# Regrouping of the MoE router preparation on the Vector engine and of the cross-attention ScalarE tasks within their software-pipelined schedules

A Trainium2 kernel in raw Bass, reviewed for correctness before it was run.

## The reference

~~~python
import numpy as np
import jax
import jax.numpy as jnp
def _softmax(x, axis=-1):
    return jax.nn.softmax(x, axis=axis)
def _gelu(x):
    return jax.nn.gelu(x, approximate=True)
def _silu(x):
    return jax.nn.silu(x)
def _sigmoid(x):
    return jax.nn.sigmoid(x)
def _layernorm(x, axis=-1, eps=1e-05):
    m = jnp.mean(x, axis=axis, keepdims=True)
    v = jnp.var(x, axis=axis, keepdims=True)
    return (x - m) / jnp.sqrt(v + eps)
def _scatter_add(tgt, idx, src, axis=0):
    return tgt.at[idx].add(src)
def _segment_sum(src, seg, n):
    return jax.ops.segment_sum(src, seg, n)
kernel_name = 'mk_macaron_d2_jaxref_r8_36fe85'
def setup_inputs(seed: int=0):
    np.random.seed(seed)
    _w = jnp.asarray
    def _L0_attn_setup():
        import jax, jax.numpy as jnp
        import numpy as np
        H = 8
        SPARSITY = 0.1
        key = jax.random.key(seed)
        ks = jax.random.split(key, 16)
        B, S, D = (2, 256, 128)
        g2 = H * H
        std = 0.02
        inp = {'x': jax.random.normal(ks[0], (B, S, D), dtype=jnp.float32), 'Wq': jax.random.normal(ks[1], (D, D)) * std, 'bq': jnp.zeros((D,)), 'Wk': jax.random.normal(ks[2], (D, D)) * std, 'bk': jnp.zeros((D,)), 'Wv': jax.random.normal(ks[3], (D, D)) * std, 'bv': jnp.zeros((D,)), 'Wo': jax.random.normal(ks[4], (D, D)) * std, 'bo': jnp.zeros((D,)), 'Wd': jax.random.normal(ks[5], (g2, g2)) * std, 'bd': jnp.zeros((g2,)), 'Wg': jax.random.normal(ks[6], (g2, D)) * std, 'bg': jnp.zeros((g2,)), 'Wgp': jax.random.normal(ks[7], (D, g2)) * std, 'bgp': jnp.zeros((D,))}
        return inp
    _L0_attn_in = _L0_attn_setup()
    def _L0_ffn_setup():
        import jax, jax.numpy as jnp
        import numpy as np
        ALPHA = 1.702
        LIMIT = 9.0
        TOP_K = 2
        def swiglu(x):
            g, v = (x[..., 0::2], x[..., 1::2])
            g = jnp.clip(g, None, LIMIT)
            v = jnp.clip(v, -LIMIT, LIMIT)
            return g * jax.nn.sigmoid(ALPHA * g) * (v + 1)
        key = jax.random.key(seed)
        ks = jax.random.split(key, 6)
        B, L, D = (2, 256, 128)
        E, F = (8, 256)
        s_gate = 1.0 / np.sqrt(D)
        s1 = 1.0 / np.sqrt(D)
        s2 = 1.0 / np.sqrt(F)
        return {'x': jax.random.normal(ks[0], (B, L, D), dtype=jnp.float32), 'gate_w': jax.random.normal(ks[1], (D, E), dtype=jnp.float32) * s_gate, 'dense_1_w': jax.random.normal(ks[2], (E, 2 * F, D), dtype=jnp.float32) * s1, 'dense_1_b': jnp.zeros((E, 2 * F), dtype=jnp.float32), 'dense_2_w': jax.random.normal(ks[3], (E, D, F), dtype=jnp.float32) * s2, 'dense_2_b': jnp.zeros((E, D), dtype=jnp.float32)}
    _L0_ffn_in = _L0_ffn_setup()
    def _L1_attn_setup():
        import jax, jax.numpy as jnp
        import numpy as np
        D_MODEL = 128
        N_HEADS = 16
        D_KEYS = 64
        D_LLM = 128
        LN_EPS = 1e-12
        key = jax.random.key(seed)
        ks = jax.random.split(key, 14)
        B, L, S = (2, 256, 256)
        AH = N_HEADS * D_KEYS
        w = 0.02
        return {'target_embedding': jax.random.normal(ks[0], (B, L, D_MODEL), jnp.float32), 'source_embedding': jax.random.normal(ks[1], (S, D_LLM), jnp.float32), 'value_embedding': jax.random.normal(ks[2], (S, D_LLM), jnp.float32), 'Wq': jax.random.normal(ks[3], (D_MODEL, AH), jnp.float32) * w, 'bq': jnp.zeros((AH,), jnp.float32), 'Wk': jax.random.normal(ks[4], (D_LLM, AH), jnp.float32) * w, 'bk': jnp.zeros((AH,), jnp.float32), 'Wv': jax.random.normal(ks[5], (D_LLM, AH), jnp.float32) * w, 'bv': jnp.zeros((AH,), jnp.float32), 'Wo': jax.random.normal(ks[6], (AH, D_MODEL), jnp.float32) * w, 'bo': jnp.zeros((D_MODEL,), jnp.float32), 'ln_g': jnp.ones((D_MODEL,), jnp.float32), 'ln_b': jnp.zeros((D_MODEL,), jnp.float32)}
    _L1_attn_in = _L1_attn_setup()
    def _L1_ffn_setup():
        import jax, jax.numpy as jnp
        import numpy as np
        B, S, D, H, E, K = (4, 128, 128, 256, 8, 2)
        key = jax.random.key(seed)
        ks = jax.random.split(key, 5)
        s = 0.02
        return {'x': jax.random.normal(ks[0], (B, S, D), jnp.float32), 'W1': jax.random.normal(ks[1], (E, H, D), jnp.float32) * s, 'b1': jnp.zeros((E, H), jnp.float32), 'W2': jax.random.normal(ks[2], (E, D, H), jnp.float32) * s, 'b2': jnp.zeros((E, D), jnp.float32), 'Wg': jax.random.normal(ks[3], (E, D), jnp.float32) * s, 'bg': jnp.zeros((E,), jnp.float32)}
    _L1_ffn_in = _L1_ffn_setup()
    _d = {'L0_attn_x': _L0_attn_in['x'], 'L0_attn_Wq': _L0_attn_in['Wq'], 'L0_attn_bq': _L0_attn_in['bq'], 'L0_attn_Wk': _L0_attn_in['Wk'], 'L0_attn_bk': _L0_attn_in['bk'], 'L0_attn_Wv': _L0_attn_in['Wv'], 'L0_attn_bv': _L0_attn_in['bv'], 'L0_attn_Wo': _L0_attn_in['Wo'], 'L0_attn_bo': _L0_attn_in['bo'], 'L0_attn_Wd': _L0_attn_in['Wd'], 'L0_attn_bd': _L0_attn_in['bd'], 'L0_attn_Wg': _L0_attn_in['Wg'], 'L0_attn_bg': _L0_attn_in['bg'], 'L0_attn_Wgp': _L0_attn_in['Wgp'], 'L0_attn_bgp': _L0_attn_in['bgp'], 'L0_ffn_gate_w': _L0_ffn_in['gate_w'], 'L0_ffn_dense_1_w': _L0_ffn_in['dense_1_w'], 'L0_ffn_dense_1_b': _L0_ffn_in['dense_1_b'], 'L0_ffn_dense_2_w': _L0_ffn_in['dense_2_w'], 'L0_ffn_dense_2_b': _L0_ffn_in['dense_2_b'], 'L1_attn_source_embedding': _L1_attn_in['source_embedding'], 'L1_attn_value_embedding': _L1_attn_in['value_embedding'], 'L1_attn_Wq': _L1_attn_in['Wq'], 'L1_attn_bq': _L1_attn_in['bq'], 'L1_attn_Wk': _L1_attn_in['Wk'], 'L1_attn_bk': _L1_attn_in['bk'], 'L1_attn_Wv': _L1_attn_in['Wv'], 'L1_attn_bv': _L1_attn_in['bv'], 'L1_attn_Wo': _L1_attn_in['Wo'], 'L1_attn_bo': _L1_attn_in['bo'], 'L1_attn_ln_g': _L1_attn_in['ln_g'], 'L1_attn_ln_b': _L1_attn_in['ln_b'], 'L1_ffn_W1': _L1_ffn_in['W1'], 'L1_ffn_b1': _L1_ffn_in['b1'], 'L1_ffn_W2': _L1_ffn_in['W2'], 'L1_ffn_b2': _L1_ffn_in['b2'], 'L1_ffn_Wg': _L1_ffn_in['Wg'], 'L1_ffn_bg': _L1_ffn_in['bg']}
    _x0 = _d['L0_attn_x']
    _d['L0_attn_x'] = jax.random.normal(jax.random.fold_in(jax.random.key(seed), 1), (8, 256, 128), dtype=_x0.dtype)
    del _x0
    return _d
def reference(L0_attn_x, L0_attn_Wq, L0_attn_bq, L0_attn_Wk, L0_attn_bk, L0_attn_Wv, L0_attn_bv, L0_attn_Wo, L0_attn_bo, L0_attn_Wd, L0_attn_bd, L0_attn_Wg, L0_attn_bg, L0_attn_Wgp, L0_attn_bgp, L0_ffn_gate_w, L0_ffn_dense_1_w, L0_ffn_dense_1_b, L0_ffn_dense_2_w, L0_ffn_dense_2_b, L1_attn_source_embedding, L1_attn_value_embedding, L1_attn_Wq, L1_attn_bq, L1_attn_Wk, L1_attn_bk, L1_attn_Wv, L1_attn_bv, L1_attn_Wo, L1_attn_bo, L1_attn_ln_g, L1_attn_ln_b, L1_ffn_W1, L1_ffn_b1, L1_ffn_W2, L1_ffn_b2, L1_ffn_Wg, L1_ffn_bg):
    def _L0_attn_ref(x, Wq, bq, Wk, bk, Wv, bv, Wo, bo, Wd, bd, Wg, bg, Wgp, bgp):
        import jax, jax.numpy as jnp
        import numpy as np
        H = 8
        SPARSITY = 0.1
        B, S, D = x.shape
        Dh = D // H
        scale = Dh ** (-0.5)
        k = max(int(S * SPARSITY), 1)
        def heads(W, b):
            return (x @ W.T + b).reshape(B, S, H, Dh).transpose(0, 2, 1, 3)
        Q, K, V = (heads(Wq, bq), heads(Wk, bk), heads(Wv, bv))
        scores = jnp.einsum('bhqd,bhkd->bhqk', Q, K) * scale
        thr = jax.lax.top_k(scores, k)[0][..., k - 1:k]
        masked = jnp.where(scores >= thr, scores, -jnp.inf)
        probs = jax.nn.softmax(masked, axis=-1)
        attn = jnp.einsum('bhqk,bhkd->bhqd', probs, V)
        attn = attn.transpose(0, 2, 1, 3).reshape(B, S, D)
        g2 = H * H
        distilled = (attn.reshape(-1, g2) @ Wd.T + bd).reshape(B, S, D)
        gate = jax.nn.sigmoid(x.mean(axis=1) @ Wg.T + bg)
        gate = (gate @ Wgp.T + bgp)[:, None, :]
        mixed = gate * distilled + (1.0 - gate) * attn
        return mixed @ Wo.T + bo
    def _L0_ffn_ref(x, gate_w, dense_1_w, dense_1_b, dense_2_w, dense_2_b):
        import jax, jax.numpy as jnp
        import numpy as np
        ALPHA = 1.702
        LIMIT = 9.0
        TOP_K = 2
        def swiglu(x):
            g, v = (x[..., 0::2], x[..., 1::2])
            g = jnp.clip(g, None, LIMIT)
            v = jnp.clip(v, -LIMIT, LIMIT)
            return g * jax.nn.sigmoid(ALPHA * g) * (v + 1)
        B, L, D = x.shape
        xf = x.reshape(B * L, D)
        gate = xf @ gate_w
        weights, sel = jax.lax.top_k(gate, k=TOP_K)
        weights = jax.nn.softmax(weights, axis=-1)
        h = jnp.einsum('ecd,td->tec', dense_1_w, xf) + dense_1_b[None]
        h = swiglu(h)
        y = jnp.einsum('edf,tef->ted', dense_2_w, h) + dense_2_b[None]
        y_sel = jnp.take_along_axis(y, sel[:, :, None], axis=1)
        out = jnp.einsum('tkd,tk->td', y_sel, weights)
        return out.reshape(B, L, D)
    def _L1_attn_ref(target_embedding, source_embedding, value_embedding, Wq, bq, Wk, bk, Wv, bv, Wo, bo, ln_g, ln_b):
        import jax, jax.numpy as jnp
        import numpy as np
        D_MODEL = 128
        N_HEADS = 16
        D_KEYS = 64
        D_LLM = 128
        LN_EPS = 1e-12
        B, L, _ = target_embedding.shape
        S = source_embedding.shape[0]
        H, E = (N_HEADS, D_KEYS)
        q = (target_embedding @ Wq + bq).reshape(B, L, H, E)
        k = (source_embedding @ Wk + bk).reshape(S, H, E)
        v = (value_embedding @ Wv + bv).reshape(S, H, E)
        eq = jax.nn.elu(q)
        ek = jax.nn.elu(k)
        qn = eq / jnp.linalg.norm(eq, axis=-1, keepdims=True)
        kn = ek / jnp.linalg.norm(ek, axis=-1, keepdims=True)
        scores = jnp.einsum('blhe,she->bhls', qn, kn)
        scale = 1.0 / np.sqrt(E).astype(np.float32)
        A = jax.nn.softmax(scale * scores, axis=-1)
        ctx = jnp.einsum('bhls,she->blhe', A, v).reshape(B, L, H * E)
        h = ctx @ Wo + bo
        x = h + target_embedding
        mu = jnp.mean(x, axis=-1, keepdims=True)
        var = jnp.mean(jnp.square(x - mu), axis=-1, keepdims=True)
        return (x - mu) / jnp.sqrt(var + LN_EPS) * ln_g + ln_b
    def _L1_ffn_ref(x, W1, b1, W2, b2, Wg, bg):
        import jax, jax.numpy as jnp
        import numpy as np
        B, S, D, H, E, K = (4, 128, 128, 256, 8, 2)
        b, s, d = x.shape
        xt = x.reshape(-1, d)
        gate_logits = xt @ Wg.T + bg
        w, idx = jax.lax.top_k(gate_logits, K)
        w = jax.nn.softmax(w, axis=1)
        h = jax.nn.relu(jnp.einsum('td,ehd->eth', xt, W1) + b1[:, None, :])
        y = jnp.einsum('eth,eoh->eto', h, W2) + b2[:, None, :]
        comb = (jax.nn.one_hot(idx, E, dtype=xt.dtype) * w[..., None]).sum(axis=1)
        out = jnp.einsum('eto,te->to', y, comb)
        return out.reshape(b, s, d)
    x = L0_attn_x
    x = x + 0.5 * _L0_ffn_ref(_layernorm(x, axis=-1), L0_ffn_gate_w, L0_ffn_dense_1_w, L0_ffn_dense_1_b, L0_ffn_dense_2_w, L0_ffn_dense_2_b)
    x = x + _L0_attn_ref(_layernorm(x, axis=-1), L0_attn_Wq, L0_attn_bq, L0_attn_Wk, L0_attn_bk, L0_attn_Wv, L0_attn_bv, L0_attn_Wo, L0_attn_bo, L0_attn_Wd, L0_attn_bd, L0_attn_Wg, L0_attn_bg, L0_attn_Wgp, L0_attn_bgp)
    x = x + 0.5 * _L0_ffn_ref(_layernorm(x, axis=-1), L0_ffn_gate_w, L0_ffn_dense_1_w, L0_ffn_dense_1_b, L0_ffn_dense_2_w, L0_ffn_dense_2_b)
    x = x + 0.5 * _L1_ffn_ref(_layernorm(x, axis=-1), L1_ffn_W1, L1_ffn_b1, L1_ffn_W2, L1_ffn_b2, L1_ffn_Wg, L1_ffn_bg)
    x = x + _L1_attn_ref(_layernorm(x, axis=-1), L1_attn_source_embedding, L1_attn_value_embedding, L1_attn_Wq, L1_attn_bq, L1_attn_Wk, L1_attn_bk, L1_attn_Wv, L1_attn_bv, L1_attn_Wo, L1_attn_bo, L1_attn_ln_g, L1_attn_ln_b)
    x = x + 0.5 * _L1_ffn_ref(_layernorm(x, axis=-1), L1_ffn_W1, L1_ffn_b1, L1_ffn_W2, L1_ffn_b2, L1_ffn_Wg, L1_ffn_bg)
    return x
_drawn_inputs = setup_inputs
def setup_inputs(seed=0):
    import zlib
    import numpy as np
    out = dict(_drawn_inputs(seed))
    spreads = {'L0_attn_bq': (0.0, 0.385),
     'L0_attn_bk': (0.0, 2.0),
     'L0_attn_bv': (0.0, 0.1),
     'L0_attn_bo': (0.0, 0.1),
     'L0_attn_bd': (0.0, 0.8),
     'L0_attn_bg': (0.0, 0.8),
     'L0_attn_bgp': (0.0, 0.609),
     'L0_ffn_dense_1_b': (0.0, 0.1),
     'L0_ffn_dense_2_b': (0.0, 0.1),
     'L1_attn_bq': (0.0, 2.0),
     'L1_attn_bk': (0.0, 2.0),
     'L1_attn_bv': (0.0, 0.277),
     'L1_attn_bo': (0.0, 0.1),
     'L1_attn_ln_g': (1.0, 0.2),
     'L1_attn_ln_b': (0.0, 0.1),
     'L1_ffn_b1': (0.0, 0.8),
     'L1_ffn_b2': (0.0, 0.1),
     'L1_ffn_bg': (0.0, 0.1)}
    factors = {'L0_attn_Wd': 8.0,
     'L0_attn_Wg': 34.277,
     'L0_attn_Wgp': 5.929,
     'L1_attn_source_embedding': 64.0,
     'L1_attn_value_embedding': 8.0,
     'L1_attn_Wq': 64.0,
     'L1_attn_Wk': 64.0,
     'L1_attn_Wv': 8.0,
     'L1_ffn_W1': 2.848}
    for name, (base, spread) in spreads.items():
        noise = np.random.default_rng([zlib.crc32(name.encode()), seed]).standard_normal(out[name].shape)
        drawn = base * np.exp(spread * noise) if base else spread * noise
        out[name] = jnp.asarray(drawn.astype(out[name].dtype))
    for name, factor in factors.items():
        out[name] = (out[name] * factor).astype(out[name].dtype)
    return out
~~~

## The kernel before

This version passed the check below.

Parts that the change does not touch are left out, as marked.

~~~python
from contextlib import ExitStack
import numpy as np
import concourse.bass as bass
from concourse import mybir
P = 128
F32 = mybir.dt.float32
BF16 = mybir.dt.bfloat16
U32 = mybir.dt.uint32
ALU = mybir.AluOpType
ACT = mybir.ActivationFunctionType
B, S, D = 8, 256, 128
T = B * S
NT = T // P
CT = 4
CN = CT * P
NC = NT // CT
E = 8
NSTAGES = 6
PARTS = 3
AHEAD = 3
ALPHA, LIMIT = 1.702, 9.0
LN_EPS, LN_EPS2 = 1e-5, 1e-12
H0, DH0 = 8, 16
TOPK = max(int(S * 0.1), 1)
ROUNDS = -(-TOPK // 8)
H1, DH1 = 16, 64
FB = H1 // 2
# ... lines 28 to 42 left out
PKB, NB = fields(("identb", P), ("sel", E * P), ("blkT", FB // 2 * P))
# ... lines 44 to 60 left out
def build(nc, packed, packed_b, x_in, out):
    ctx = ExitStack()
    with ctx:
        def sb(name, cols, dt=F32, rows=P):
            return ctx.enter_context(nc.sbuf_tensor(name, [rows, cols], dt))
        def sem(name):
            return ctx.enter_context(nc.semaphore(name))
# ... lines 68 to 72 left out
        bank = [ctx.enter_context(nc.psum_tensor(f"bank{i}", [P, CN], F32)) for i in range(8)]
# ... lines 74 to 90 left out
        lgT = sb("lgT", CN, F32, E)
        small = {n: sb(n, c) for n, c in dict(lg=CT * E, mx=CT * 8, dif=CT, th=CT, idf=2 * CT, pw=2 * CT,
                                              eq=2 * CT * E, comb=CT * E, rest=CT * E).items()}
        midx = sb("midx", CT * 8, U32)
# ... lines 95 to 108 left out
        class Moe:
# ... lines 110 to 117 left out
            PREP_LINKS = 12
            def dve_norm(self, e, c):
                g = self.base + c
                if isinstance(c, int) and c == 0:
                    self.taken_over("dve", e)
                self.x_ready(e, c)
                for t in range(CT):
# ... lines 125 to 129 left out
                i.then_inc(self.ev["mv"], 1)
            def pool_rstd(self, e, c):
                g = self.base + c
                alone(e, self.ev["mv"], g + 1, s_const)
                e.tensor_scalar(rstd[:, CT:2 * CT], mv[:, 1:2 * CT:2], LN_EPS, None, ALU.add).then_inc(self.ev["ve"], 1)
                wait(e, self.ev["ve"], g + 1)
                e.tensor_tensor(rstd[:, 0:CT], rstd[:, CT:2 * CT], mhalf[:, 0:CT], ALU.pow).then_inc(self.ev["rstd"], 1)
            def dve_xn(self, e, c):
                g = self.base + c
                wait(e, self.ev["rstd"], g + 1)
# ... lines 140 to 143 left out
                i.then_inc(self.ev["xn"], 1)
            def pe_T(self, e, c):
                g = self.base + c
                wait(e, self.ev["xn"], g + 1)
                if isinstance(c, int) and c == 0:
                    self.taken_over("pe", e)
                for t in range(CT):
                    i = e.transpose(bank[0][:, t * P:t * P + P], xn[:, t * P:t * P + P], cst("ident"))
# ... lines 152 to 157 left out
                g = self.base + c
                wait(e, self.ev["xnT"], g + 1)
                e.matmul(bank[0][0:E, :], cst(self.k + "_gw"), xnT[:, bass.ds(c * CN, CN)],
                         start=True, stop=True).then_inc(self.ev["LT"], 1)
            def act_lgT(self, e, c):
                g = self.base + c
                wait(e, self.ev["LT"], g + 1)
                bias = cst(self.k + "_gb", rows=slice(0, E))
                e.activation(lgT[:, :], bank[0][0:E, :], ACT.Identity, bias=bias).then_inc(self.ev["lgT"], 1)
            def pe_LG(self, e, c):
                g = self.base + c
                alone(e, self.ev["lgT"], g + 1, s_const)
                for t in range(CT):
                    i = e.transpose(bank[0][:, t * E:t * E + E], lgT[:, t * P:t * P + P],
                                    cst("ident", 0, E, slice(0, E)))
                i.then_inc(self.ev["LG"], 1)
            def dve_top2(self, e, c):
                g = self.base + c
                m = small
                ch = self.ch = Chain(e, self.ev["dv"], g * self.PREP_LINKS, s_const)
                wait(e, self.ev["LG"], g + 1)
                ch(e.tensor_copy(m["lg"][:, :], bank[0][:, 0:CT * E]))
                for t in range(CT):
                    i = e.max(m["mx"][:, 8 * t:8 * t + 8], m["lg"][:, E * t:E * t + E])
                ch(i)
                mx = m["mx"][:, :].rearrange("p (t k) -> p t k", k=8)
                e.tensor_tensor(m["dif"][:, :], mx[:, :, 0], mx[:, :, 1], ALU.subtract).then_inc(self.ev["dif"], 1)
                for t in range(CT):
                    i = e.max_index(midx[:, 8 * t:8 * t + 8], m["mx"][:, 8 * t:8 * t + 8], m["lg"][:, E * t:E * t + E])
                ch(i)
            def act_th(self, e, c):
                g = self.base + c
                wait(e, self.ev["dif"], g + 1)
                e.activation(small["th"][:, :], small["dif"][:, :], ACT.Tanh, scale=0.5).then_inc(self.ev["th"], 1)
            def dve_comb(self, e, c):
                g = self.base + c
                m, ch = small, self.ch
                ids = midx[:, :].rearrange("p (t k) -> p t k", k=8)
                for k in range(2):
                    i = e.tensor_copy(m["idf"][:, k * CT:k * CT + CT], ids[:, :, k])
                ch(i)
                wait(e, self.ev["th"], g + 1)
                e.tensor_scalar(m["pw"][:, 0:CT], m["th"][:, :], 0.5, 0.5, ALU.mult, ALU.add)
                e.tensor_scalar(m["pw"][:, CT:2 * CT], m["th"][:, :], -0.5, 0.5, ALU.mult, ALU.add)
                def bc(a):
                    return a.unsqueeze(2).to_broadcast([P, 2 * CT, E])
                def wide(a):
                    return a.rearrange("p (k e) -> p k e", e=E)
                ch(e.tensor_tensor(wide(m["eq"][:, :]), wide(cst("iota")), bc(m["idf"][:, :]), ALU.is_equal))
                ch(e.tensor_tensor(wide(m["eq"][:, :]), wide(m["eq"][:, :]), bc(m["pw"][:, :]), ALU.mult))
                ch(e.tensor_tensor(m["comb"][:, :], m["eq"][:, 0:CT * E], m["eq"][:, CT * E:], ALU.add))
                part = comb3[:, :].rearrange("p (t k e) -> p t k e", k=PARTS, e=E)
                f = m["comb"][:, :].rearrange("p (t e) -> p t e", e=E)
                r = m["rest"][:, :].rearrange("p (t e) -> p t e", e=E)
                wait(e, self.ev["CT"], g)
                ch(e.tensor_copy(part[:, :, 0, :], f))
                ch(e.tensor_tensor(r, f, part[:, :, 0, :], ALU.subtract))
                ch(e.tensor_copy(part[:, :, 1, :], r))
                ch(e.tensor_tensor(r, r, part[:, :, 1, :], ALU.subtract))
                ch(e.tensor_copy(part[:, :, 2, :], r))
                e.sem_inc(self.ev["c3"], 1)
                assert ch.n == self.PREP_LINKS, ch.n
            def pe_CT(self, e, c):
                g = self.base + c
                wait(e, self.ev["c3"], g + 1)
                to = bank[0][:, :].bitcast(BF16)
                for t in range(CT):
                    i = e.transpose(to[0:PARTS * E, t * P:t * P + P], comb3[:, t * PARTS * E:(t + 1) * PARTS * E],
                                    cst("identb"))
                i.then_inc(self.ev["CT"], 1)
            def act_cT(self, e, c):
                g = self.base + c
                wait(e, self.ev["CT"], g + 1)
                e.activation(combT[:, bass.ds(c * CN, CN)], bank[0][:, :].bitcast(BF16)[0:PARTS * E, 0:CN],
                             ACT.Copy).then_inc(self.ev["cT"], 1)
            HOOKS = dict(
                dve={0: dve_norm, 1: dve_xn, 6: dve_top2, 8: dve_comb},
                pool={0: pool_rstd},
                pe={2: pe_T, 4: pe_LT, 5: pe_LG, 11: pe_CT},
                act={2: act_xnT, 4: act_lgT, 7: act_th, 11: act_cT})
            def hooks(self, which, e, u, c, nxt):
                if self.beside:
                    self.beside(which, e, u)
                if nxt is not None and u in self.HOOKS[which]:
                    self.HOOKS[which][u](self, e, nxt)
            def first(self, which, e, pos):
                if pos in self.HOOKS[which]:
                    self.HOOKS[which][pos](self, e, 0)
            def before(self, c, u, k):
                return (self.base + c) * 2 * E + (u - k if u < AHEAD else max(u - k, 0))
            def pe_first(self, e, c, u):
                g = self.base + c
                if u == 0:
                    wait(e, self.ev["xnT"], g + 1)
                wait(e, self.ev["s2"] if self.glu else self.ev["sg"], self.before(c, u, 1))
                xc = xnT[:, bass.ds(c * CN, CN)]
                if self.glu:
                    if u % 4 == 0:
                        e.wait_ge(s_w[u // 4], 16)
                    for s in range(2):
                        w = (u % 4 * 2 + s) * P
                        i = e.matmul(bank[4 + 2 * s + u % 2][:, :], cst(f"m0_w1{u // 4}", w, w + P), xc, start=True, stop=True)
                else:
                    i = e.matmul(bank[4 + u % 2][:, :], cst("m1_w1", u * P, u * P + P), xc, start=True, stop=True)
                i.then_inc(self.ev["h"], 1)
            def pe_comb(self, e, c, x_):
                if x_ == 0:
                    alone(e, self.ev["cT"], self.base + c + 1, s_const)
                alone(e, self.ev["s2"], self.before(c, 2 * x_, 2), s_const)
                e.matmul(bank[2 + x_ % 2][:, :], cst("sel", x_ * P, x_ * P + P, slice(0, PARTS * E)),
                         combT[:, bass.ds(c * CN, CN)], start=True, stop=True).then_inc(self.ev["cb"], 1)
            def pe_second(self, e, c, u):
                g = self.base + c
                if u == 0:
                    alone(e, self.ev["ye"], g, s_const)
                    for k in range(PARTS):
                        e.matmul(bank[1][:, :], b2p[self.k][:, k * D:k * D + D], combT[:, bass.ds(c * CN, CN)],
                                 start=k == 0, stop=False)
                wait(e, self.hbuf, g * 2 * E + u + 1)
                w2 = cst(f"m0_w2{u // 4}", u % 4 * D, u % 4 * D + D) if self.glu else cst("m1_w2", u * D, u * D + D)
                e.matmul(bank[1][:, :], w2, hb[:, (u % 4) * CN:(u % 4 + 1) * CN],
                         start=False, stop=u == 2 * E - 1).then_inc(self.ev["y"], 1)
            def act_unit(self, e, c, u):
                wait(e, self.ev["h"], (self.base + c) * 2 * E + u + 1)
                wait(e, self.ev["s2"], self.before(c, u, 1))
                o = sg[:, (u % 2) * CN:(u % 2 + 1) * CN]
                if self.glu:
                    i = e.activation(o, bank[4 + u % 2][:, :], ACT.Silu, bias=b1s[:, u:u + 1], scale=ALPHA)
# ... lines 286 to 315 left out
            def start(self, which, e):
                if which == "pe":
                    for u in range(AHEAD):
                        self.pe_both(e, 0, u)
                    self.pe_second(e, 0, 0)
                for u in range(AHEAD):
                    if which == "act":
                        self.act_unit(e, 0, u)
                    elif which == "dve":
                        self.dve_unit(e, 0, u, (0, u - 1, False) if u else None)
            def pe_both(self, e, c, u):
# ... lines 327 to 329 left out
            def pe_chunk(self, e, c, nxt):
                g = self.base + c
                second = [(c, u) for u in range(1, 2 * E)] + [(nxt, 0)]
                for n, at in enumerate(self.rotated(c, nxt)):
                    if at is not None:
                        self.pe_both(e, *at)
                    if self.beside:
                        self.beside("pe", e, n - 0.5)
                    if second[n][0] is not None:
                        self.pe_second(e, *second[n])
                    self.hooks("pe", e, n, c, nxt)
                wait(e, self.ev["ye"], g + 1)
                if nxt is None:
# ... lines 343 to 346 left out
            def act_chunk(self, e, c, nxt):
                g = self.base + c
                for n, at in enumerate(self.rotated(c, nxt)):
                    if n == 2 * E - 1:
                        wait(e, self.ev["y"], (g + 1) * 2 * E)
                        wait(e, self.ev["yt"], g)
                        e.activation(yT[:, :], bank[1][:, :], ACT.Copy).then_inc(self.ev["ye"], 1)
                    if self.beside:
                        self.beside("act", e, n - 0.5)
                    if at is not None:
                        self.act_unit(e, *at)
                    self.hooks("act", e, n, c, nxt)
            def dve_chunk(self, e, c, nxt):
                g = self.base + c
                last = (c, AHEAD - 1, False)
                for n, at in enumerate(self.rotated(c, nxt)):
                    self.hooks("dve", e, n, c, nxt)
                    if at is not None:
                        self.dve_unit(e, *at, last)
                        last = at
                    if self.beside:
                        self.beside("dve", e, n + 0.5)
                if self.glu and nxt is None:
                    self.dve_h(e, *last)
# ... lines 371 to 374 left out
            def pool_chunk(self, e, c, nxt):
                for u in range(2 * E):
                    self.hooks("pool", e, u, c, nxt)
                    if self.beside:
                        self.beside("pool", e, u + 0.5)
            def run(self, which, e, start, ahead, bank0_free):
                self.beside, self.bank0_free = None, bank0_free
                start(which, e)
                self.start(which, e)
                chunk = dict(pe=self.pe_chunk, act=self.act_chunk, dve=self.dve_chunk, pool=self.pool_chunk)[which]
                if self is m1a:
                    self.beside = a1.keys
                    chunk(e, 0, 1)
                    self.beside = None
                with e.Fori(1 if self is m1a else 0, NC - 1) as c:
                    chunk(e, c, c + 1)
                self.beside = ahead
                chunk(e, NC - 1, None)
        class Sparse:
            PAIRS = H0 // 2
            STEPS = 2 * PAIRS
            TK = 2 * (2 * ROUNDS - 1)
            SCALE = DH0 ** -0.5
            def __init__(self, name, x_ready):
                self.x_ready = x_ready
                self.ev = events(name, ("st", "mv", "ve", "rstd", "xn", "T", "xT", "q", "qe", "k", "ke", "V", "Ve", "th", "gs", "gp",
                          "gate", "S", "c", "tk", "nm", "e", "mk", "p", "PT", "pT", "PV", "den", "nrm", "aT", "aTe",
                          "ds", "mi", "mx", "o", "x"))
            def dve_norm(self, e, b, p):
                self.x_ready(e, b, p)
                for t in range(2):
# ... lines 406 to 410 left out
                i.then_inc(self.ev["mv"], 1)
            def pool_rstd(self, e, b, p):
                alone(e, self.ev["mv"], b + 1, s_const)
                e.tensor_scalar(rstd[:, CT:CT + 2], mv[:, 1:4:2], LN_EPS, None, ALU.add).then_inc(self.ev["ve"], 1)
                wait(e, self.ev["ve"], b + 1)
                e.tensor_tensor(rstd[:, 0:2], rstd[:, CT:CT + 2], mhalf[:, 0:2], ALU.pow).then_inc(self.ev["rstd"], 1)
            def dve_xn(self, e, b, p):
                wait(e, self.ev["rstd"], b + 1)
                wait(e, self.ev["T"], b)
# ... lines 420 to 422 left out
                i.then_inc(self.ev["xn"], 1)
            def pe_T(self, e, b, p):
                wait(e, self.ev["xn"], b + 1)
                wait(e, self.ev["gate"], b)
                for t in range(2):
                    i = e.transpose(bank[0][:, t * P:t * P + P], xn[:, t * P:t * P + P], cst("ident"))
                i.then_inc(self.ev["T"], 1)
            def act_xT(self, e, b, p):
                wait(e, self.ev["T"], b + 1)
                e.activation(axT[:, :], bank[0][:, 0:S], ACT.Copy, accum_out=xsum[:, :]).then_inc(self.ev["xT"], 1)
# ... lines 433 to 559 left out
            def pe_PV(self, e, A, a):
                p, g, m = a // self.STEPS % 2, a // self.PAIRS % 2, a % self.PAIRS
                W = DH0 + 1
# ... lines 563 to 574 left out
            def dve_nrm(self, e, b, g):
                W = DH0 + 1
# ... lines 577 to 616 left out
            TASKS = dict(
                dve=((0, dve_norm, 1), (1, dve_xn, 1), (6, dve_Ve, 1), (6, dve_mix, -1), (7, dve_x, -1)),
                pool=((0, pool_rstd, 1),),
                pe=((1, pe_T, 1), (2, pe_q, 1), (3, pe_k, 1), (4, pe_V, 1), (6, pe_gp, 1),
                    (3, pe_aT, -1), (4, pe_ds, -1)),
                act=((1, act_xT, 1), (2, act_qe, 1), (3, act_ke, 1), (4, act_th, 1), (3, act_aT, -1)))
            def tasks(self, which, e, b, a, first, final):
                r, p = a % self.STEPS, a // self.STEPS % 2
# ... lines 625 to 627 left out
            def step(self, which, e, b, a, first=False, final=False):
                r = a % self.STEPS
                A = b * self.STEPS + r
# ... lines 631 to 635 left out
                def call(f, n):
                    if at(n) is not None:
                        f(e, *at(n))
                if which == "pe":
                    call(self.pe_S, 2)
                    if r == 6 and not first:
                        self.pe_o(e, b - 1, 0)
                    call(self.pe_PT, -1)
                    call(self.pe_PV, -2)
                elif which == "act":
                    call(self.act_e, 0)
                    call(self.act_c, 2)
                    call(self.act_pT, -1)
                elif which == "pool":
                    self.tasks(which, e, b, a, first, final)
                    call(self.pool_sel, 0)
                else:
# ... lines 653 to 659 left out
                    call(self.dve_topk, 0)
                if which in ("pe", "act"):
                    self.tasks(which, e, b, a, first, final)
                if final:
                    self.ahead(which, e, 2 * r)
                    self.ahead(which, e, 2 * r + 1)
            def first(self, which, e, pos):
                if pos == 2:
                    e.wait_ge(s_const, 3)
                for r, task, to in self.TASKS[which]:
                    if to > 0 and pos == 2 * r + 1:
                        task(self, e, 0, 0)
                if which == "dve" and pos == 15:
                    self.dve_gate(e, 0, 0)
            def run(self, which, e, start, ahead, bank0_free):
                start(which, e)
                self.ahead = ahead
                for A in range(2):
                    if which == "pe":
                        self.pe_S(e, A, A)
                    if which == "act":
                        self.act_c(e, A, A)
                N_ = self.STEPS
# ... lines 683 to 689 left out
                if which == "pe":
                    A = B * N_
# ... lines 692 to 694 left out
                    self.pe_aT(e, B - 1, 1), self.pe_ds(e, B - 1, 1), self.pe_o(e, B - 1, 1)
                elif which == "act":
                    self.act_pT(e, B * N_ - 1, 2 * N_ - 1)
                    self.act_aT(e, B - 1, 1)
                elif which == "dve":
                    self.dve_nrm(e, B - 1, 1), self.dve_mix(e, B - 1, 1), self.dve_x(e, B - 1, 1)
        class Unit:
# ... lines 702 to 710 left out
        class Cross:
            G = FB // 2
            base = 0
            def __init__(self, name, x_ready):
                self.x_ready = x_ready
                self.ev = events(name, ("st", "mv", "ve", "rstd", "xn", "T", "xT", "q", "rr", "mn", "ex", "eq", "sq", "ss", "sse", "ri", "sp", "rT",
                          "rp", "rb", "qn", "S", "e", "PV", "de", "den", "nrm", "O", "z", "z2", "st2", "mv2", "ve2",
                          "rstd2", "x", "V", "Ve", "keep"))
            def dve_norm(self, e, c):
                self.x_ready(e, c)
                for t in range(CT):
# ... lines 722 to 726 left out
                i.then_inc(self.ev["mv"], 1)
            def pool_rstd(self, e, c):
                alone(e, self.ev["mv"], c + 1, s_const)
                e.tensor_scalar(rstd[:, CT:2 * CT], mv[:, 1:2 * CT:2], LN_EPS, None, ALU.add).then_inc(self.ev["ve"], 1)
                wait(e, self.ev["ve"], c + 1)
                e.tensor_tensor(rstd[:, 0:CT], rstd[:, CT:2 * CT], mhalf[:, 0:CT], ALU.pow).then_inc(self.ev["rstd"], 1)
            def dve_xn(self, e, c):
                wait(e, self.ev["rstd"], c + 1)
                wait(e, self.ev["T"], c)
# ... lines 736 to 739 left out
                i.then_inc(self.ev["xn"], 1)
            def pe_T(self, e, c):
                wait(e, self.ev["xn"], c + 1)
                wait(e, self.ev["xT"], c)
                for t in range(CT):
                    i = e.transpose(bank[0][:, t * P:t * P + P], xn[:, t * P:t * P + P], cst("ident"))
                i.then_inc(self.ev["T"], 1)
            def act_xT(self, e, c):
                wait(e, self.ev["T"], c + 1)
                e.activation(xnT[:, bass.ds(c * CN, CN)], bank[0][:, :], ACT.Copy).then_inc(self.ev["xT"], 1)
# ... lines 750 to 760 left out
            def act_relu(self, e, u, f):
                F = f + self.G * u.g
# ... lines 763 to 766 left out
            def dve_min(self, e, u, f):
                F = f + self.G * u.g
# ... lines 769 to 884 left out
            def pe_O(self, e, c, f):
                if f == 0:
                    wait(e, self.ev["z"], c)
                    e.matmul(bank[1][:, :], cst("ones", rows=slice(0, 1)), cst("a1_bo", rows=slice(0, 1)), start=True, stop=False)
                wait(e, self.ev["nrm"], FB * c + f + 1)
                for q in range(CT):
                    i = e.matmul(bank[1][:, q * P:q * P + P], ctxb[:, (f % 2) * CN + q * P:(f % 2) * CN + q * P + P],
                                 cst("a1_wo", f * P, f * P + P), start=False, stop=f == FB - 1 and q == CT - 1)
                i.then_inc(self.ev["O"], 1)
            def dve_tail(self, e, c):
                wait(e, self.ev["O"], FB * c + FB)
                wait(e, self.ev["keep"], c + 1)
                wait(e, self.ev["x"], c)
                e.tensor_tensor(z[:, :], bank[1][:, :], tkeep[:, :], ALU.add).then_inc(self.ev["z"], 1)
                alone(e, self.ev["z"], c + 1, s_const)
                for t in range(CT):
                    i = e.bn_stats(stats2[:, 6 * t:6 * t + 6], z[:, t * P:t * P + P])
                i.then_inc(self.ev["st2"], 1)
                alone(e, self.ev["st2"], c + 1, s_const)
                for t in range(CT):
                    i = e.bn_aggr(mv2[:, 2 * t:2 * t + 2], stats2[:, 6 * t:6 * t + 6])
                i.then_inc(self.ev["mv2"], 1)
            def pool_end(self, e, c):
                zz = z[:, :].rearrange("p (q d) -> p q d", q=CT)
                def row(name):
                    return cst(name).unsqueeze(1).to_broadcast([P, CT, D])
                ch = Chain(e, self.ev["z2"], c * 4, s_const)
                alone(e, self.ev["rstd2"], c + 1, s_const)
                for t in range(CT):
                    i = e.tensor_scalar(z[:, t * P:t * P + P], z[:, t * P:t * P + P], mv2[:, 2 * t:2 * t + 1], rstd2[:, t:t + 1],
                                        ALU.subtract, ALU.mult)
                ch(i)
                ch(e.tensor_tensor(zz, zz, row("a1_g"), ALU.mult))
                ch(e.tensor_tensor(zz, zz, row("a1_b"), ALU.add))
                xc = x[:, bass.ds(c * CN, CN)]
                ch(e.tensor_tensor(xc, xc, z[:, :], ALU.add))
                e.sem_inc(self.ev["x"], 1)
            def pool_keep(self, e, c):
                alone(e, self.ev["xn"], c + 1, s_const)
                alone(e, self.ev["z"], c, s_const)
                e.tensor_copy(tkeep[:, :], xn[:, :]).then_inc(self.ev["keep"], 1)
            def pool_tail(self, e, c):
                alone(e, self.ev["mv2"], c + 1, s_const)
                e.tensor_scalar(rstd2[:, CT:2 * CT], mv2[:, 1:2 * CT:2], LN_EPS2, None, ALU.add).then_inc(self.ev["ve2"], 1)
                wait(e, self.ev["ve2"], c + 1)
                e.tensor_tensor(rstd2[:, 0:CT], rstd2[:, CT:2 * CT], mhalf[:, 0:CT], ALU.pow).then_inc(self.ev["rstd2"], 1)
            UNIT = dict(
                pe=each_block(pe_q, 0) + [(2, pe_ss, 0), (2, pe_ss, 1), (3, pe_ss, 2), (4, pe_ss, 3), (6, pe_rT)] + each_block(pe_rb, 7, 0),
                act=[(7, act_rT), (5, act_sse)] + each_block(act_ex, 1) + each_block(act_relu, 0) + each_block(act_sq, 1),
                dve=[(6, dve_split)] + each_block(dve_elu, 1) + each_block(dve_min, 0) + each_block(dve_qn, 7, 0),
                pool=[(5, pool_ri)])
            NORM = dict(pe=[(5, pe_T)], act=[(5, act_xT)], dve=[(3, dve_norm), (4, dve_xn)], pool=[(3, pool_rstd)])
            def unit(self, which, e, u, k, of=slice(None)):
                for at, task, *f in [t for t in self.UNIT[which] if t[0] == k][of]:
                    task(self, e, u, *f)
            def norm(self, which, e, c, k):
                for at, task in self.NORM[which]:
                    if at == k:
                        task(self, e, c)
            def step(self, which, e, c, h, nxt, last=None):
                half, k = h // 8, h % 8
                u = Unit(nxt if half else c, 1 - half) if half == 0 or nxt is not None else None
                def beside(of=slice(None)):
                    if u is not None:
                        self.unit(which, e, u, k, of)
                if which == "pe":
                    if k < 7:
                        self.pe_S(e, c, h + 1)
                        if k < 4:
                            beside(slice(0, 1))
                        self.pe_PV(e, c, h)
                        if h == 1 and last is not None:
                            self.pe_O(e, last, FB - 1)
                        beside(slice(1 if k < 4 else 0, None))
                    else:
                        self.pe_PV(e, c, h)
                        beside(slice(0, 2))
                        if half == 0:
                            self.pe_S(e, c, h + 1)
                        elif nxt is not None:
                            self.pe_S(e, nxt, 0)
                        beside(slice(2, None))
                    if h % 2 == 0 and h > 2:
                        self.pe_O(e, c, h // 2 - 2)
                    elif h == 0 and last is not None:
                        self.pe_O(e, last, FB - 2)
                elif which == "act":
                    self.act_e(e, c, h)
                    if k == 5:
                        beside()
                    if h > 0:
                        self.act_cp(e, c, h - 1)
                    elif last is not None:
                        self.act_cp(e, last, H1 - 1)
                    if k != 5:
                        beside()
                elif which == "dve":
                    n = 1 if 0 < k < 7 else 0
                    pair = (c, h // 2 - 1) if h > 0 else (last, FB - 1)
                    beside(slice(0, n))
                    if h % 2 == 0 and pair[0] is not None:
                        self.dve_rec(e, *pair)
                    beside(slice(n, None))
                    if h % 2 == 0 and pair[0] is not None:
                        self.dve_nrm(e, *pair)
                    if h == 2 and last is not None:
                        self.dve_tail(e, last)
                else:
                    beside()
                if half == 0 and nxt is not None:
                    self.norm(which, e, nxt, k)
                if half == 1 and nxt is None:
                    self.ahead(which, e, 2 * k)
                    self.ahead(which, e, 2 * k + 1)
            def chunk(self, which, e, c, nxt):
                if which == "pool":
                    self.pool_keep(e, c)
                for h in range(3, H1):
                    self.step(which, e, c, h, nxt)
                if nxt is not None:
                    for h in range(3):
                        self.step(which, e, nxt, h, None, last=c)
                elif which == "pe":
                    self.pe_O(e, c, FB - 2)
                    self.pe_O(e, c, FB - 1)
                elif which == "act":
                    self.act_cp(e, c, H1 - 1)
                elif which == "dve":
                    self.dve_rec(e, c, FB - 1)
                    self.dve_nrm(e, c, FB - 1)
                    self.dve_tail(e, c)
                if which == "pool":
                    self.pool_tail(e, c)
                    self.pool_end(e, c)
            def keys(self, which, e, pos):
                for n in (0, 1) if pos == 0 else (2, 3) if pos == 1 else ():
                    if which == "pe":
                        self.pe_V(e, n)
                    elif which == "dve":
                        self.dve_V(e, n)
                if pos == 1 and which in ("pe", "act"):
                    wait(e, self.ev["Ve"], 4)
                n = int(2 * (pos - 1.5))
                if 0 <= n < 28 and n % 14 % 2 == 0 or n in (13, 27):
                    self.unit(which, e, Unit(None, n // 14), 7 if n % 14 == 13 else n % 14 // 2)
            def first(self, which, e, pos):
                if pos == 0 and which == "dve":
                    wait(e, ms["T"], m1a.base + NC)
                for k in range(8):
                    if pos == k - 3:
                        self.norm(which, e, 0, k)
                    if pos == 3 + 1.5 * k:
                        self.unit(which, e, Unit(0, 0), k)
            def run(self, which, e, start, ahead, bank0_free):
                start(which, e)
                self.ahead = ahead
                if which == "pe":
                    self.pe_S(e, 0, 0)
                for h in range(3):
                    self.step(which, e, 0, h, None)
                with e.Fori(0, NC - 1) as c:
                    self.chunk(which, e, c, c + 1)
                self.chunk(which, e, NC - 1, None)
        kn = sb("kn", FB * S)
        qn = sb("qn", FB * CN)
        exb = sb("exb", 2 * CN)
        rrb, sqb = vb, s2b
        ssb = sb("ssb", CT * FB)
        rib = sb("rib", CT * FB)
        rp3 = sb("rp3", CT * PARTS * FB, BF16)
        rp = sb("rp", CN, BF16, PARTS * FB)
        VO = sb("VO", 2 * FB * 3 * DH1)
        AT = hb
        sS = sb("sS", 4 * 2 * S)
        ctxb, denb = sS[:, 0:2 * CN], sS[:, 2 * CN:4 * CN]
        tkeep = sb("tkeep", CN)
        z = yT
        stats2 = sb("stats2", CT * 6)
        mv2 = sb("mv2", CT * 2)
        rstd2 = sb("rstd2", 2 * CT)
        axT = sb("axT", S)
        xsum = sb("xsum", 1)
        qT = [sb(f"qT{n}", 2 * S) for n in range(2)]
        kT = [sb(f"kT{n}", 2 * S) for n in range(2)]
        V0 = [sb(f"V0{n}", 2 * H0 * (DH0 + 1)) for n in range(2)]
        gsm = sb("gsm", 2, F32, 64)
        bgh = sb("bgh", 1, F32, 64)
        gate = [sb(f"gate{n}", 2) for n in range(2)]
        wk, msk = sg[:, 0:2 * S], vb[:, 0:2 * S]
        m8s = sb("m8s", 4 * 8 * ROUNDS)
        negm = sb("negm", 4)
        eS, pS, pT = hb[:, 0:4 * S], hb[:, 4 * S:8 * S], qn[:, 0:4 * S]
        rden = sb("rden", H0)
        attn, aT, mixt, mix = (s2b[:, n * S:n * S + S] for n in range(4))
        SILU_MAX = float(ALPHA * LIMIT / (1.0 + np.exp(-ALPHA * LIMIT)))
        b1s = sb("b1s", 2 * E)
        b1v = sb("b1v", 2 * E)
        b2p = {k: sb("b2p_" + k, PARTS * D, BF16, PARTS * E) for k in ("m0", "m1")}
        b2r = sb("b2r", D)
        def setup_dve(e):
            ch = Chain(e, s_setup, 0, s_const)
            e.memset(mhalf[:, :], -0.5).then_inc(s_const, 1)
            e.wait_ge(s_ld[0], 16)
# ... lines 1088 to 1114 left out
        def a0_done(which, e):
            wait(e, a0.ev["gate"] if which == "pe" else a0.ev["T"], B)
        def a1_done(which, e):
            if which == "pe":
                wait(e, a1.ev["xT"], NC)
            else:
# ... lines 1121 to 1136 left out
        def run_all(which, e):
            for n, stage in enumerate(stages):
                def start(which, e, n=n):
# ... lines 1140 to 1146 left out
                    elif stage is m1a:
                        wait(e, ms["hb"], stage.base * 2 * E)
                    elif which != "pool":
                        wait(e, stages[n - 1].ev["x"], stages[n - 1].base + NC)
                def ahead(which, e, pos, n=n):
                    if n == 0 and which == "dve" and pos == 0:
                        setup_late(e)
                    if n + 1 < len(stages):
# ... lines 1155 to 1181 left out
        def _(e):
# ... lines 1183 to 1185 left out
            e.wait_ge(s_const, 1)
            run_all("pool", e)
        @block.scalar
        def _(e):
            e.wait_ge(s_start, 1)
            e.wait_ge(s_const, 2)
            run_all("act", e)
        @block.vector
        def _(e):
            e.wait_ge(s_start, 1)
            setup_dve(e)
            run_all("dve", e)
        @block.tensor
        def _(e):
# ... lines 1200 to 1202 left out
            e.wait_ge(s_const, 2)
            run_all("pe", e)
def pack(names, n, parts):
    a = np.zeros((P, n), np.float32)
# ... lines 1207 to 1210 left out
def kernel(**inputs):
# ... lines 1212 to 1266 left out
    def arg(name, a):
        arrays[name] = np.ascontiguousarray(a)
        return nc.dram_tensor(name, a.shape, mybir.dt.from_np(a.dtype), kind="ExternalInput").ap()
# ... lines 1270 to 1273 left out
    out = nc.dram_tensor("out", (B, S, D), F32, kind="ExternalOutput").ap()
# ... lines 1275 to 1278 left out
~~~

## The change

The change spreads latency-sensitive side work more evenly through the pipelined stages. The Vector engine's long combine-weight task is cut in two: the top-2 weights are still built at position 8, and the three-way bf16 split into `comb3` moves to position 9, so one expert unit runs between the halves. In cross-attention, ScalarE evacuates the transposed input one step later (`act_xT` at 6), and every step now runs the context copy before the side tasks. `first` runs all norm tasks of a position before the unit tasks, because `act_xT` now shares position 3 with the first unit.

~~~diff
--- before.py
+++ after.py
@@ -205,8 +205,11 @@
                     return a.rearrange("p (k e) -> p k e", e=E)
                 ch(e.tensor_tensor(wide(m["eq"][:, :]), wide(cst("iota")), bc(m["idf"][:, :]), ALU.is_equal))
                 ch(e.tensor_tensor(wide(m["eq"][:, :]), wide(m["eq"][:, :]), bc(m["pw"][:, :]), ALU.mult))
                 ch(e.tensor_tensor(m["comb"][:, :], m["eq"][:, 0:CT * E], m["eq"][:, CT * E:], ALU.add))
+            def dve_parts(self, e, c):
+                g = self.base + c
+                m, ch = small, self.ch
                 part = comb3[:, :].rearrange("p (t k e) -> p t k e", k=PARTS, e=E)
                 f = m["comb"][:, :].rearrange("p (t e) -> p t e", e=E)
                 r = m["rest"][:, :].rearrange("p (t e) -> p t e", e=E)
                 wait(e, self.ev["CT"], g)
@@ -230,9 +233,9 @@
                 wait(e, self.ev["CT"], g + 1)
                 e.activation(combT[:, bass.ds(c * CN, CN)], bank[0][:, :].bitcast(BF16)[0:PARTS * E, 0:CN],
                              ACT.Copy).then_inc(self.ev["cT"], 1)
             HOOKS = dict(
-                dve={0: dve_norm, 1: dve_xn, 6: dve_top2, 8: dve_comb},
+                dve={0: dve_norm, 1: dve_xn, 6: dve_top2, 8: dve_comb, 9: dve_parts},
                 pool={0: pool_rstd},
                 pe={2: pe_T, 4: pe_LT, 5: pe_LG, 11: pe_CT},
                 act={2: act_xnT, 4: act_lgT, 7: act_th, 11: act_cT})
             def hooks(self, which, e, u, c, nxt):
@@ -932,9 +935,9 @@
                 pe=each_block(pe_q, 0) + [(2, pe_ss, 0), (2, pe_ss, 1), (3, pe_ss, 2), (4, pe_ss, 3), (6, pe_rT)] + each_block(pe_rb, 7, 0),
                 act=[(7, act_rT), (5, act_sse)] + each_block(act_ex, 1) + each_block(act_relu, 0) + each_block(act_sq, 1),
                 dve=[(6, dve_split)] + each_block(dve_elu, 1) + each_block(dve_min, 0) + each_block(dve_qn, 7, 0),
                 pool=[(5, pool_ri)])
-            NORM = dict(pe=[(5, pe_T)], act=[(5, act_xT)], dve=[(3, dve_norm), (4, dve_xn)], pool=[(3, pool_rstd)])
+            NORM = dict(pe=[(5, pe_T)], act=[(6, act_xT)], dve=[(3, dve_norm), (4, dve_xn)], pool=[(3, pool_rstd)])
             def unit(self, which, e, u, k, of=slice(None)):
                 for at, task, *f in [t for t in self.UNIT[which] if t[0] == k][of]:
                     task(self, e, u, *f)
             def norm(self, which, e, c, k):
@@ -969,16 +972,13 @@
                     elif h == 0 and last is not None:
                         self.pe_O(e, last, FB - 2)
                 elif which == "act":
                     self.act_e(e, c, h)
-                    if k == 5:
-                        beside()
                     if h > 0:
                         self.act_cp(e, c, h - 1)
                     elif last is not None:
                         self.act_cp(e, last, H1 - 1)
-                    if k != 5:
-                        beside()
+                    beside()
                 elif which == "dve":
                     n = 1 if 0 < k < 7 else 0
                     pair = (c, h // 2 - 1) if h > 0 else (last, FB - 1)
                     beside(slice(0, n))
@@ -1032,8 +1032,9 @@
                     wait(e, ms["T"], m1a.base + NC)
                 for k in range(8):
                     if pos == k - 3:
                         self.norm(which, e, 0, k)
+                for k in range(8):
                     if pos == 3 + 1.5 * k:
                         self.unit(which, e, Unit(0, 0), k)
             def run(self, which, e, start, ahead, bank0_free):
                 start(which, e)
~~~

## The check

The check is the build for the chip, then a run in the instruction-level simulator with its race detector on. The run must end, and the outputs must be finite and agree with the reference within bounds. The ways it can end:

A. it passes
B. a data race: two accesses to the same memory (SBUF, PSUM or DRAM) that nothing orders, a PSUM bank conflict among them
C. a semaphore race: a wait that different increments can meet, or an increment or clear that is not ordered with a wait and can change what the wait sees
D. deadlock or hang: instructions wait on each other for ever, whether the build finds the cycle, the simulator stops, or the run times out
E. NaN or inf turns up in an output or on the way
F. wrong values: finite, but they differ from the reference by more than the check allows
G. a read of memory that was never written or still holds another tile's data, or an access out of bounds
H. the build refuses the kernel: no space, an operand or instruction that the hardware rules do not allow, or a check of the builder such as low-precision accumulation
I. the chip stops the program with an error

## The review, before the run

**Cross, bank 0.** This is the riskiest place.
- `pe_T` writes all 512 columns of `bank[0]` at PE step 5, and `act_xT` now reads them at ACT step 6, after `act_e(6)` and `act_cp(5)`.
- Rewriting is guarded by `wait(e, self.ev["xT"], c)` in `pe_T`. The next stage's handover uses `wait(e, a1.ev["xT"], NC)`. Both are tied to the event, not to a step.
- A guard that held only through program order could break here. PE step 6 runs `pe_PV`, which consumes `act_e(6)`, and then `pe_rT`. Formerly `act_e(6)` followed `act_xT` on ScalarE; now it precedes it. If `pe_rT` wrote bank 0 without its own `xT` wait, that would be a race.
- The bank of `pe_rT` is in the omitted lines. Two things speak against bank 0. `a1_done` names `xT` as the event that frees it. The key units also run beside m1a, whose router preparation owns bank 0.
- `ss` cannot be in bank 0: `pe_T` at step 5 waits for no `sse`, and the earlier version passed.

**Consumers of `xnT`.**
- For the next chunk, `pe_q` starts at h=8, two steps after `act_xT` at h=6.
- For chunk 0, `act_xT` falls at position 6−3=3, the position of unit step 0 (3+1.5·0).
- In the old single loop, k=0 would have run the unit before k=6 ran the norm. `act_relu` would then have waited for a `q` that needs `xT`, a cycle. The two separate loops put `act_xT` first.
- Walk of position 3 in m1a's last chunk: ScalarE finishes unit 6, whose `h` PE issues in `pe_both` at n=3. It then takes T (PE position 2, after DVE position 1) and gives `xT`. PE proceeds to `pe_q`, then ACT and DVE read q. No back edge.
- An `xT` wait in `pe_q` must already exist. The old order, ACT position 2 against PE position 3, had no other link.

**Trip counts of `xT`.** There is one increment from `first` (chunk 0) and one at h=6 of each of the NC−1 loop trips. The last chunk has `nxt` None and runs no norm. The total is NC=4, as `a1_done` expects. The calls with h<3 also pass `nxt` None, so nothing is doubled.

**The step-5 swap.**
- `act_cp(h-1)` needs PV of step h−1, which PE issues before `pe_ss(3)` of that step.
- For h=13, the context buffer of pair 6 was last read by `pe_O(c,4)` at PE step 12, fed by `dve_nrm` at DVE step 10.
- None of these waits for `sse` of this step. The chain `sse` → `pool_ri` (5) → `dve_split` (6) → `pe_rT` (6) stays forward.

**`dve_parts`.**
- It takes `self.ch` from the same traced pass (`dve_top2` at 6, `dve_comb` at 8, parts at 9), so the symbolic `g` matches.
- Links: 2 in top2, 4 in comb, 5 in parts plus the idf copy as written. More exactly, top2 gives lg, max and max_index (3), comb gives idf, eq, eq, comb (4), and parts gives 5. The total is 12, equal to `PREP_LINKS`, and the assert moved with the end.
- `comb` is written under a chain link before parts reads it. Expert units lie between, and in m1a the keys task at 8.5 (unit 1, step 0). `dve_split` falls at 7.5 and 14.5, outside the window, so scratch sharing there would not matter.
- `wait(e, self.ev["CT"], g)` still protects `comb3`, and `c3` is still incremented once per chunk.
- `pe_CT` stays at 11, after DVE position 9. DVE's extra unit between needs only PE and ACT work from n≤8.
- When Sparse or Cross runs `first`, positions 8 and 9 are called back to back, which is the old order.

**Remaining points.** Shapes, dtypes and arithmetic are unchanged. No new memory, operand form or table function appears, and every buffer is written before its read as before.

**Least trust:** the hidden bank of `pe_rT` relative to the later `act_xT`.

Chances: A 87%, B 6%, C 1%, D 4%, E 0.5%, F 0.5%, G 0.5%, H 0.5%, I 0%.
Forecast: A.

## The result

The version passed the check.

## An earlier try

An earlier version of this change deadlocked:

~~~text
DeadlockException: Deadlock detected!
simulate(): machine quiescent with 5 timeline(s) still parked — deadlock:
  core 0 I-2057: parked on SemWait { wait: SyncWait { sync_type: semaphore, id: 184, ant_name: Some("a1_q"), wait_mode: sem_ge_imm, wait_value: Some(10), wait_reg: None }, receive_overhead_ns: 4 }
  core 0 I-6544: parked on SemWait { wait: SyncWait { sync_type: semaphore, id: 185, ant_name: Some("a1_rr"), wait_mode: sem_ge_imm, wait_value: Some(10), wait_reg: None }, receive_overhead_ns: 11 }
  core 0 I-65: parked on SemWait { wait: SyncWait { sync_type: semaphore, id: 139, ant_name: Some("moe_x"), wait_mode: sem_ge_imm, wait_value: Some(17), wait_reg: None }, receive_overhead_ns: 0 }
  core 0 I-824: parked on SemWait { wait: SyncWait { sync_type: semaphore, id: 191, ant_name: Some("a1_sse"), wait_mode: sem_ge_imm, wait_value: Some(4), wait_reg: None }, receive_overhead_ns: 8 }
  core 0 I-9199: parked on SemWait { wait: SyncWait { sync_type: semaphore, id: 183, ant_name: Some("a1_xT"), wait_mode: sem_ge_imm, wait_value: Some(2), wait_reg: None }, receive_overhead_ns: 12 }
  Core 0: ACT waits for PE, PE waits for ACT.
[cut]
~~~

From that version to this one:

~~~diff
--- before.py
+++ after.py
@@ -1027,18 +1027,19 @@
                 n = int(2 * (pos - 1.5))
                 if 0 <= n < 28 and n % 14 % 2 == 0 or n in (13, 27):
                     self.unit(which, e, Unit(None, n // 14), 7 if n % 14 == 13 else n % 14 // 2)
             def first(self, which, e, pos):
                 if pos == 0 and which == "dve":
                     wait(e, ms["T"], m1a.base + NC)
                 for k in range(8):
                     if pos == k - 3:
                         self.norm(which, e, 0, k)
+                for k in range(8):
                     if pos == 3 + 1.5 * k:
                         self.unit(which, e, Unit(0, 0), k)
             def run(self, which, e, start, ahead, bank0_free):
                 start(which, e)
                 self.ahead = ahead
                 if which == "pe":
                     self.pe_S(e, 0, 0)
                 for h in range(3):
                     self.step(which, e, 0, h, None)
~~~

## Which parts matter

Each of these was run through the same check:

- the change without its part at lines 234 to 234 (from `dve={0: dve_norm, 1: dve_xn, 6: dve_top2, 8: dve_comb},`) of the kernel before: deadlocked ("DeadlockException: Deadlock detected! / simulate(): machine quiescent with 20 timeline(s) still parked — deadlock: /   core 0 I-10420: parked on DeviceAcquire { device: Engine { engine: Activation, component: WAIT_STAGE }, role: OTHER, parts: DeviceParts { mask: 65535, mode: 0 } }")
- the change without its part at lines 936 to 936 (from `NORM = dict(pe=[(5, pe_T)], act=[(5, act_xT)], dve=[(3, dve_norm), (4,`) of the kernel before: passed the check

## Why

**Position 3 of `first` in cross-attention.** This is the place that decided between passing and hanging. `norm` runs step k at position k − 3, and `unit` runs step k at position 3 + 1.5·k. With `act=[(6, act_xT)]`, `act_xT` falls at 6 − 3 = 3, and unit step 0 falls at 3 as well. Before the change `act_xT` was at position 2, so the two never met.

The earlier try had one loop over k for both tests. At position 3, k = 0 ran the unit before k = 6 ran the norm. In ScalarE's code order that put `act_relu` of the first query unit ahead of `act_xT`. On the Tensor engine `pe_T` comes at position 2 and `pe_q` at position 3.

`act_relu` waits for the q that `pe_q` produces. `pe_q` waits for the `xT` that `act_xT` would give, and `act_xT` stood behind `act_relu` in the same queue. The tool's text agrees: waits parked on `a1_q` and `a1_xT`, and "ACT waits for PE, PE waits for ACT."

The counts fit too, if the omitted `wait` helper adds one. `a1_xT` ≥ 2 is then chunk 0. `a1_q` ≥ 10 is the ninth block, the first after two key units of four blocks each.

The only difference from that try is the added second `for k in range(8):`. It runs every norm task of a position before any unit task, so `act_xT` precedes `act_relu`. Position 3 is the only clash: norm positions end at 7 − 3 = 4, and unit positions below 6 are 3 and 4.5. Moving `act_xT` to step 7 would put it at position 4, behind unit step 0, and should bring the cycle back even with two loops (not run).

**`act_xT` at step 6 in the loop.** In the steady state it runs at h = 6 for the next chunk, and that chunk's first query unit starts at h = 8. In the printed code, `bank[0]` is written again after `wait(e, self.ev["xT"], c)` in `pe_T`, or after `wait(e, a1.ev["xT"], NC)` at the handover. Both follow the event and not the step. `xT` gets one increment from `first` and one in each of the NC − 1 = 3 trips, so 4 in all. The run with `act_xT` back at step 5 also passed, so the move is not needed for correctness. The split loop is needed only because of it.

**`dve_parts`.** Links: `dve_top2` 3, `dve_comb` 4, `dve_parts` 5, which makes `PREP_LINKS = 12`. It continues the same `self.ch`, keeps `wait(e, self.ev["CT"], g)` before writing `comb3`, and increments `c3` once per chunk. Position 9 still precedes `pe_CT` at 11.

Leaving the entry out of `HOOKS` deadlocked. The one increment of `c3` in the printed code is then never issued, and `pe_CT` has `wait(e, self.ev["c3"], g + 1)`. The assert went along with `dve_parts`, so the build did not object. The one parked line printed for that run does not name `c3`.

**The swap at k = 5.** `act_cp(h - 1)` needs the PV of step h − 1, which the Tensor engine issues a step earlier. `act_sse` now comes just after it. No separate run shows this part alone.

**Not settled.** The bank of `pe_rT` is in omitted lines; beside the review's two indirect arguments, the race detector's silence is what speaks for it. The kernel before ran the same split at position 8, inside `dve_comb`; no run places it later than position 9, so how much slack it has there is unknown.

## On a chip

No run on a chip is shown. The skill page "PSUM — Partial Sum Buffer" says two engines that touch one bank and quadrant at the same time raise an error and can return wrong data, so the chip relies on the same `T`, `xT` and handover waits for `bank[0]`; whether the race detector covers every such overlap at real timings is not shown. The code's order of waits does not depend on timing, so the absence of the cycle at position 3 should carry over.

## The review in hindsight

The forecast was right, and the deciding step was the walk of position 3: "In the old single loop, k=0 would have run the unit before k=6 ran the norm. `act_relu` would then have waited for a `q` that needs `xT`, a cycle." That is the deadlock of the earlier try, found before any run, though the paragraph under The change already names the shared position. Its inference that `pe_q` already waits for `xT` also agrees with the wait parked on `a1_xT`.

The review ranked the bank of `pe_rT` as least trusted. The runs show that the sharp edge was the order inside `first`; that point sat second and was closed properly.

One real flaw: the link count begins with "2 in top2, 4 in comb, 5 in parts plus the idf copy as written", which is wrong, and is then replaced by the correct 3 + 4 + 5. The review did not say that dropping the `9: dve_parts` entry would escape the moved assert and hang, as the run without it did.

## What to carry to other kernels

When a task moves to another step of a software pipeline, recompute its position in every place that maps steps to positions, the warm-up path included, and look for a new tie with another task, or for a task that it now falls behind. There, write out each engine's queue in order: a wait placed in the same queue before the task that indirectly feeds it is a cycle, however correct the counts are. When one task is split in two, check that the second half is scheduled at all, because an assert that moved with it cannot catch its absence.
